# A change to a kernel

A Trainium2 kernel in raw Bass. Each change is traced through the code before it is run; then its result is given, and at the end why.

## The inputs

From the reference program:

~~~python
kernel_name = 'mk_seq_postln_d2_jaxref_r8_50f977'
~~~

The reference program's inputs, by name, type and shape:

~~~text
L0_attn_x: float32 [8, 512, 128]
L0_attn_Wq: float32 [128, 128]
L0_attn_Wm: float32 [128, 128]
L0_attn_W1: float32 [128, 256]
L0_attn_W2: float32 [256, 128]
L0_attn_g1: float32 [128]
L0_attn_b1: float32 [128]
L0_attn_g2: float32 [128]
L0_attn_b2: float32 [128]
L0_ffn_router_w: float32 [64, 128]
L0_ffn_w_gate: float32 [64, 128, 96]
L0_ffn_w_up: float32 [64, 128, 96]
L0_ffn_w_down: float32 [64, 96, 128]
L0_ffn_ws_gate_up: float32 [128, 192]
L0_ffn_ws_down: float32 [96, 128]
L1_attn_ln_w: float32 [128]
L1_attn_ln_b: float32 [128]
L1_attn_Wh: float32 [128, 512]
L1_attn_bh: float32 [512]
L1_attn_Wqk: float32 [128, 128]
L1_attn_bqk: float32 [128]
L1_attn_qk_w: float32 [4, 128]
L1_attn_qk_b: float32 [4, 128]
L1_attn_rel_table: float32 [32]
L1_attn_Wout: float32 [256, 128]
L1_attn_bout: float32 [128]
L1_ffn_Wg: float32 [8, 128]
L1_ffn_W1: float32 [8, 512, 128]
L1_ffn_b1: float32 [8, 512]
L1_ffn_Wo: float32 [128, 256]
L1_ffn_bo: float32 [128]
~~~

## The kernel

This version passes the check below. Parts that the changes do not touch are left out, as marked.

~~~python
import numpy as np
import concourse.bass as bass
from concourse import mybir
from contextlib import ExitStack
F32 = mybir.dt.float32
F32R = mybir.dt.float32r
I32 = mybir.dt.int32
U32 = mybir.dt.uint32
ALU = mybir.AluOpType
ACT = mybir.ActivationFunctionType
AX = mybir.AxisListType
P = 128
B, L, D = 8, 512, 128
T = B * L
NT = L // P
PAIRS = B // 2
EPS = 1e-5
H0, DH = 8, 16
ATTN_EPS = 1e-6
# ... lines 20 to 26 stand in the diff
STRUCK = 3.0e38
G, HID, QK = 32, 256, 128
BIAS_SCALE = float(QK) ** 0.5
NBUCKET, MAXDIST = 32, 128
E1, H1 = 8, 256
# ... lines 32 to 39 left out
def bcast_last(ap, n):
    shape = list(ap.shape) + [n]
    return ap.unsqueeze(len(shape) - 1).broadcast_to(shape)
# ... lines 43 to 61 left out
class StageA:
    N = B
    N_WEIGHTS = 10
    def __init__(self, sb, sem, where):
        self.b = b = {}
        def k(name, shape, dt=F32):
            b[name] = sb("a_" + name, shape, dt, where=where)
        k("Wq", [P, D]); k("Wm", [P, D]); k("W1", [P, 2 * D]); k("W2", [P, 2, D]); k("rw", [E0, D]); k("rwT", [P, E0])
        k("g1", [P, D]); k("g2", [P, D]); k("b12", [P, 2, D])
# ... lines 71 to 84 stand in the diff
            x1_sb x1T_mm x1T_kept lgt_mm lg_sb pick d_sb ex_sb mask_sb w_sb maskT_mm maskT_sb rank_mm key_sb""".split()}
        self.x_loaded = [sem(f"a_x_loaded{u}") for u in range(2)]
# ... lines 87 to 93 stand in the diff
    def consts(self, pool):
        g, b, s, nc = self.nc.gpsimd, self.b, self.s, self.nc
        c = [0]
        def chain(ins):
            c[0] += 1
            ins.then_inc(s["consts"], 1)
            pool.wait_ge(s["consts"], c[0])
# ... lines 101 to 105 left out
        chain(g.affine_select(out=hm, in_=hm, compare_op=ALU.is_ge, fill=0.0, base=0, pattern=[[-DH, H0], [0, DH]], channel_multiplier=1))
        chain(g.affine_select(out=hm, in_=hm, compare_op=ALU.is_ge, fill=0.0, base=DH - 1, pattern=[[DH, H0], [0, DH]], channel_multiplier=-1))
        chain(g.affine_select(out=hi, in_=hi, compare_op=ALU.is_ge, fill=0.0, base=0, pattern=[[-DH, H0]], channel_multiplier=1))
        chain(g.affine_select(out=hi, in_=hi, compare_op=ALU.is_ge, fill=0.0, base=DH - 1, pattern=[[DH, H0]], channel_multiplier=-1))
# ... lines 110 to 112 left out
        pool.wait_ge(s["weights"], 16 * self.N_WEIGHTS)
# ... lines 114 to 127 stand in the diff
    def sync_weights(self, sp, i):
# ... lines 129 to 136 left out
        for dst, src in smalls:
# ... lines 138 to 148 left out
    def store(self, sp, n):
        u, at = n % 2, self.seq(n)
# ... lines 151 to 176 left out
                g.tensor_tensor(b["rstd"][:, :], b["var"][:, :], b["eps"][:, :], ALU.add).then_inc(s["var_eps"], 1)
                pool.wait_ge(s["var_eps"], n + 1)
                g.tensor_tensor(b["rstd"][:, :], b["rstd"][:, :], b["mhalf"][:, :], ALU.pow).then_inc(s["rstd"], 1)
# ... lines 180 to 191 left out
    def act(self, act):
        a, b, s, bank = self.nc.scalar, self.b, self.s, self.bank
# ... lines 194 to 201 left out
        def square_sums(name, src, at):
            for j in range(NT):
                c = slice(j * D, (j + 1) * D)
                ins = a.activation(b[name][:, c], src[:, c], ACT.Square, scale=float(1.0 / np.sqrt(D)), accum_out=b["var"][:, at + j:at + j + 1])
            return ins
# ... lines 207 to 212 left out
        for k in range(self.N + 3):
# ... lines 214 to 237 left out
            if n < self.N:
# ... lines 239 to 241 left out
                a.copy(b["featT"][:, :], bank[1][:, :]).then_inc(s["featT_sb"], 1)
# ... lines 243 to 245 left out
            if 0 <= n < self.N:
# ... lines 247 to 253 stand in the diff
                a.activation(b[f"ex{n % 2}"][:, :], b[f"ex{n % 2}"][:, :], ACT.Exp).then_inc(s["ex_sb"], 1)
            n = k - 2
            if 0 <= n < self.N:
# ... lines 257 to 259 left out
                for j in range(NT):
                    ins = a.activation(b[f"xw{n % 2}"][:, j, 0:D], b[f"r{n % 2}"][:, j * D:(j + 1) * D], ACT.Identity,
                                       scale=b["rstd3"][:, j:j + 1], bias=b["nmu"][:, j:j + 1])
                ins.then_inc(s["x1_sb"], 1)
# ... lines 264 to 276 stand in the diff
                act.wait_ge(s["x1T_mm"], n + 1)
                a.copy(self.x1T_all[:, at * L:(at + 1) * L], bank[0][:, :]).then_inc(s["x1T_kept"], 1)
            if k + 1 < self.N:
                copy_xT(k + 1)
            if 0 <= n < self.N:
                act.wait_ge(s["lgt_mm"], n + 1)
                if n >= 2:
                    act.wait_ge(s["mask_sb"], n - 1)
                a.copy(b[f"lg{n % 2}"][:, :], bank[5][:, 0:NT * E0]).then_inc(s["lg_sb"], 1)
# ... lines 286 to 291 left out
    def dve(self, dve):
        v, b, s, bank, pair = self.nc.vector, self.b, self.s, self.bank, self.pair
        def setup():
# ... lines 295 to 298 left out
            v.tensor_scalar(b["wmu"][:, 0:3], b["wmu"][:, 0:3], 1.0 / D, None, ALU.mult).then_inc(s["setup_dve"], 1)
            dve.wait_ge(s["setup_dve"], 2)
            v.tensor_scalar(b["Wmc"][:, :], b["Wm"][:, :], b["wmu"][:, 0:1], None, ALU.subtract)
# ... lines 302 to 307 stand in the diff
            if n:
                dve.wait_ge(s["add"], 2 * n)
            v.tensor_tensor(b["g" + name][:, :].rearrange("p (j d) -> p j d", d=D), src[:, :].rearrange("p (j d) -> p j d", d=D),
                            bcast_mid(g[:, :], NT), ALU.mult).then_inc(s[f"g{name}_sb"], 1)
        for k in range(self.N + 3):
# ... lines 313 to 329 left out
            if 0 <= m < self.N:
                lg, ex = b[f"lg{m % 2}"][:, :].rearrange("p (j e) -> p j e", e=E0), b[f"ex{m % 2}"][:, :].rearrange("p (j e) -> p j e", e=E0)
                zap = b["zap"][:, :].rearrange("p (j e) -> p j e", e=E0)
# ... lines 333 to 345 left out
                v.tensor_tensor(ex, lg, bcast_last(b["top"][:, :, 0], E0), ALU.subtract).then_inc(s["d_sb"], 1)
# ... lines 347 to 360 left out
            if 0 <= m < self.N:
                dve.wait_ge(s["pick"], 5 * m + 1)
# ... lines 363 to 366 left out
            if n < self.N:
# ... lines 368 to 370 left out
                v.tensor_tensor(b["kvs"][:, 0:D], bank[7][:, 0:D], b["headmask"][:, 0:D], ALU.mult)
# ... lines 372 to 380 stand in the diff
            if 0 <= n < self.N:
                gain("m", n)
# ... lines 383 to 389 stand in the diff
                dve.wait_ge(s["pick"], 5 * m + 3)
                v.tensor_reduce(b["esum"][:, :], ex, AX.X, ALU.add).then_inc(s["pick"], 1)
                dve.wait_ge(s["pick"], 5 * m + 4)
                v.reciprocal(b["esum"][:, :], b["esum"][:, :]).then_inc(s["pick"], 1)
                dve.wait_ge(s["pick"], 5 * m + 5)
                if m >= 2:
                    dve.wait_ge(self.xw_stored[m % 2], 32 * (m // 2))
                v.tensor_tensor(b[f"xw{m % 2}"][:, :, D:ROW], ex, bcast_last(b["esum"][:, :], E0), ALU.mult).then_inc(s["w_sb"], 1)
            n = k
            if n < self.N:
# ... lines 400 to 408 left out
                for x in range(2):
# ... lines 410 to 422 stand in the diff
                dve.wait_ge(s["rstd"], n + 1)
                dve.wait_ge(s["r_step"], n + 1)
                for name, at in (("m", 0), ("l", NT)):
# ... lines 426 to 428 left out
                    for j in range(NT):
# ... lines 430 to 441 stand in the diff
            for j in range(NT):
                ins = t.transpose(dst[:, j * P:(j + 1) * P], src(j), ident[:, :])
            return ins
# ... lines 445 to 449 left out
        def setup_transposes():
            pe.wait_ge(s["weights"], 16 * self.N_WEIGHTS)
            t.transpose(bank[4][:, 0:D], b["Wm"][:, :], ident[:, :]).then_inc(s["setup_pe"], 1)
            t.transpose(bank[5][:, 0:E0], b["rw"][:, :], ident[0:E0, 0:E0]).then_inc(s["setup_pe"], 1)
# ... lines 454 to 461 left out
        for k in range(self.N + 3):
# ... lines 463 to 470 stand in the diff
                if n == 0:
# ... lines 472 to 498 left out
            if 0 <= n < self.N:
# ... lines 500 to 502 left out
                for j in range(NT):
# ... lines 504 to 517 stand in the diff
                pe.wait_ge(s["kvs_sb"], n + 1)
# ... lines 519 to 523 left out
            if 0 <= n < self.N:
                if n == self.N - 1:
                    unread(20, bank[0])
# ... lines 527 to 541 stand in the diff
                if k - 1 >= self.N:
# ... lines 543 to 555 left out
class StageC:
# ... lines 557 to 559 left out
        def k(name, shape, dt=F32):
            keep[name] = sb("c_" + name, shape, dt)
# ... lines 562 to 575 left out
        self.setup_pool = sem("c_setup_pool")
        self.act_setup = sem("c_setup_act")
# ... lines 578 to 582 left out
        def k(name, shape, dt=F32):
            b[name] = sb("c_" + name, shape, dt)
# ... lines 585 to 622 left out
        for dst, src in loads:
# ... lines 624 to 633 left out
    def setup_pool_early(self, pool):
        g, k = self.nc.gpsimd, self.k
        c = [0]
        def chain(ins):
            c[0] += 1
            ins.then_inc(self.setup_pool, 1)
            pool.wait_ge(self.setup_pool, c[0])
# ... lines 641 to 643 left out
        ins = g.tensor_scalar(k["ext"][:, G - 1:G - 1 + exact], k["rel"][:, 0:exact], BIAS_SCALE, None, ALU.mult)
# ... lines 645 to 659 left out
        chain(g.affine_select(out=k["shift"][:, 0:P - 1], in_=k["shift"][:, 0:P - 1], compare_op=ALU.not_equal, fill=-1.0, base=1 - P,
                              pattern=[[0, P - 1]], channel_multiplier=1))
# ... lines 662 to 664 left out
        self.pool_c = c
# ... lines 666 to 677 stand in the diff
        pool.wait_ge(self.act_setup, 1)
# ... lines 679 to 691 stand in the diff
        chain(g.tensor_copy(k["wg_hl"][:, 0:E1], k["wgT"][:, :]))
        chain(g.tensor_tensor(k["wg_hl"][:, E1:], k["wgT"][:, :], k["wg_hl"][:, 0:E1].bitcast(F32), ALU.subtract))
        pool.wait_ge(self.setup_skew, 16 * (1 + P // G))
        chain(g.affine_select(out=k["biasT"][:, :], in_=k["biasT"][:, :], compare_op=ALU.is_ge, fill=MASKED, base=0,
                              pattern=[[1, P]], channel_multiplier=-1))
        self.pool_done = self.pool_c[0]
    def setup_pe(self, pe):
        t, k, bank = self.nc.tensor, self.k, self.bank
        pe.wait_ge(self.setup_loaded, 16 * self.n_loads)
        pe.wait_ge(self.setup_pool, self.pool_consts)
        t.transpose(bank[3][:, 0:NROWS], k["rows"][:, :], self.ident[0:NROWS, 0:NROWS])
        t.transpose(bank[3][:, 64:64 + E1], k["wg8c"][:, :], self.ident[0:E1, 0:E1])
# ... lines 704 to 709 stand in the diff
            ins = t.matmul(dst, k["last"][:, :], k["bias_row"][:, c], start=False, stop=True)
        ins.then_inc(self.setup_cols, 1)
    def setup_act(self, act):
        a, k, bank = self.nc.scalar, self.k, self.bank
        act.wait_ge(self.setup_cols, 1)
# ... lines 715 to 723 stand in the diff
# ... lines 724 to 757 left out
    def store_out(self, sp, f, u, half):
        dst = self.out_view[f] if isinstance(f, int) else self.out_view[bass.ds(f, 1)].rearrange("o p j d -> (o p) j d")
# ... lines 760 to 764 left out
        def rstd(name, n, step, at, done, j=slice(0, NT)):
# ... lines 766 to 768 left out
            g.tensor_tensor(rs, var, k["eps"][:, j], ALU.add).then_inc(s[step], 1)
            pool.wait_ge(s[step], at)
            g.tensor_tensor(rs, rs, k["mhalf"][:, j], ALU.pow).then_inc(s[done], 1)
# ... lines 772 to 822 left out
                g.tensor_tensor(rs, var, k["eps"][:, :], ALU.add).then_inc(s["rz_step"], 1)
# ... lines 824 to 826 left out
                g.tensor_tensor(rq, rq, k["mhalf"][:, :], ALU.pow).then_inc(s["rz_step"], 1)
# ... lines 828 to 831 left out
                g.tensor_tensor(rs, rs, k["mhalf"][:, :], ALU.pow).then_inc(s["rz_step"], 1)
# ... lines 833 to 844 left out
    def act(self, act):
        a_, b, s, k, bank = self.nc.scalar, self.b, self.s, self.k, self.bank
        cols, SIG = k["cols"], ACT.Sigmoid
        X, Y, Z = bank[5], bank[6], bank[7]
# ... lines 849 to 919 left out
    def dve(self, dve):
        v, b, s, k, bank = self.nc.vector, self.b, self.s, self.k, self.bank
        cols = k["cols"]
        X, Y, Z = bank[5], bank[6], bank[7]
# ... lines 924 to 962 left out
        def norm(name, dst, src, rs, done, tiles=range(NT)):
# ... lines 964 to 1031 left out
                v.tensor_tensor(mask, b["zap"][:, :], lg, ALU.not_equal)
# ... lines 1033 to 1040 left out
                ins = v.tensor_reduce(b["esum"][:, :], t3(em), AX.X, ALU.add)
# ... lines 1042 to 1109 left out
    def pe(self, pe):
        t, b, s, k, bank = self.nc.tensor, self.b, self.s, self.k, self.bank
        X, Y, Z = bank[5], bank[6], bank[7]
        ident = self.ident
        def split3(dst, w_hi, w_lo, x_hi, x_lo, start=True, stop=True):
            t.matmul(dst, w_hi, x_hi, start=start, stop=False)
            t.matmul(dst, w_hi, x_lo, start=False, stop=False)
# ... lines 1117 to 1122 stand in the diff
            for c in range(4):
                ins = t.transpose(bank[q % 4][:, c * P:(c + 1) * P], k["w1n"][:, 4 * q + c, :], ident[:, :])
            ins.then_inc(s["w1_mm"], 1)
        pe.wait_ge(self.setup_pool, self.pool_done)
        def fill(n, dst=bank[4]):
# ... lines 1128 to 1156 left out
        def body(pe, ur, ua, r=None, a=None, f=None, t=None):
# ... lines 1158 to 1161 left out
            for q in range(2 * E1):
# ... lines 1163 to 1237 left out
                if a is not None:
# ... lines 1239 to 1251 left out
                    if q == AT["lg"]:
# ... lines 1253 to 1256 left out
                        for j in range(NT):
                            tok = slice(j * P, (j + 1) * P)
                            at = 256 + j * 2 * E1
# ... lines 1260 to 1263 left out
def build(nc, x_in, Wq, Wm, W1, W2, g1, b1, g2, b2, router_w, w_gate, w_up, w_down, ws_gate_up, ws_down,
          ln_w, ln_b, Wh, bh, Wqk, bqk, qk_w, qk_b, rel_table, Wout, bout, Wg, W1e, b1e, Wo, bo, out):
    ctx = ExitStack()
    with ctx:
        def scope():
            return ExitStack()
        def sb(name, shape, dt=F32, where=ctx):
            return where.enter_context(nc.sbuf_tensor(name, shape, dt))
        def sem(name):
            return ctx.enter_context(nc.semaphore(name))
        table = nc.dram_tensor("token_rows", (T + 1, ROW), F32, kind="Internal").ap()
        contrib = nc.dram_tensor("routed_rows", (NKEY, D), F32, kind="Internal").ap()
        ident = sb("ident", [P, P])
        base_all = sb("base_all", [P, B, NT * D])
# ... lines 1278 to 1282 left out
        C = StageC(nc, sb, sem)
        AB = scope()
        x1T_all = sb("x1T_all", [P, T], where=AB)
        y_all = x1T_all
        rows_all = sb("rows_all", [P, EP * ROW], where=AB)
        ZCOLS = 4096
# ... lines 1289 to 1296 stand in the diff
        wd_e = sb("wd_early", [F0, 2 * EP_EARLY, D], where=AB)
        wsgu_sb = sb("wsgu_sb", [P, 2 * F0], where=AB)
        wsd_sb = sb("wsd_sb", [F0, D], where=AB)
# ... lines 1300 to 1302 left out
        A = scope()
        SA = StageA(sb, sem, A)
# ... lines 1305 to 1312 left out
        bank = [pair[k // 2][:, k % 2, :] for k in range(8)]
# ... lines 1314 to 1316 left out
        s_ = {n: sem(n) for n in names}
        gathered = [sem(f"gathered{m}") for m in range(8)]
        zero_view = contrib.rearrange("(n p f) d -> n p (f d)", p=P, f=ZCOLS // D)
# ... lines 1320 to 1329 stand in the diff
            k = 2 * (pair - EP_EARLY)
            return wgu_l[:, k:k + 2], wd_l[:, k:k + 2]
        def expert_silu(act, m):
# ... lines 1333 to 1335 left out
            nc.scalar.activation(sil[m % 2][:, :], bank[2 + m % 2][0:F0, 0:P], ACT.Silu).then_inc(s_["sil_sb"], 1)
        def expert_weigh(dve, m):
            dve.wait_ge(s_["y_mm"], m + 1)
            for h in range(2):
                part = slice(h * CAP, (h + 1) * CAP)
# ... lines 1341 to 1362 left out
        C.pair = pair
        C.bank, C.ident, C.landing, C.base_all = bank, ident, landing, base_all
        C.rows_scattered, C.y_sb, C.base_sb = s_["rows_scattered"], s_["y_sb"], s_["base_sb"]
        C.first_part = [(sem_, 16 + at) for sem_, at in ((SA.x_loaded[0], 16 * (B // 2 + 1)), (SA.x_loaded[1], 16 * (B // 2)),
                                                         (SA.xw_stored[0], 32 * PAIRS), (SA.xw_stored[1], 32 * PAIRS))]
        C.skew = nc.dram_tensor("bias_rows", (G, 2 * G - 1), F32, kind="Internal").ap()
        C.contrib_view = contrib.rearrange("(b j p k) d -> b p j (k d)", j=NT, p=P, k=K0N)
        C.out_view = out.rearrange("b (j p) d -> b p j d", p=P)
        C.inputs = dict(Wq=Wq, ln_w=ln_w, ln_b=ln_b, Wh=Wh, bh=bh, Wqk=Wqk, bqk=bqk, qk_w=qk_w, qk_b=qk_b, rel_table=rel_table,
# ... lines 1372 to 1378 stand in the diff
        block = ctx.enter_context(nc.Block())
        @block.gpsimd
        def _(pool):
            g = nc.gpsimd
            count = [0]
            def chain(ins):
                count[0] += 1
                ins.then_inc(s_["pool_setup"], 1)
                pool.wait_ge(s_["pool_setup"], count[0])
            chain(g.memset(ident[:, :], 0.0))
            g.affine_select(out=ident[:, :], in_=ident[:, :], compare_op=ALU.not_equal, fill=1.0, base=0,
                            pattern=[[-1, P]], channel_multiplier=1).then_inc(s_["ident_ready"], 1)
# ... lines 1391 to 1420 stand in the diff
                g.indirect_dma_start(rows_all[:, m * ROW:(m + 1) * ROW], None, table,
                                     bass.IndirectOffsetOnAxis(ap=tok_row[:, m:m + 1], axis=0)).then_inc(gathered[m % 8], 16)
            def scatter(m):
# ... lines 1424 to 1434 stand in the diff
            SA.sync_weights(sp, dict(Wm=Wm, W1=W1, Wq=Wq, router_w=router_w, W2=W2, g1=g1, g2=g2, b1=b1, b2=b2,
# ... lines 1436 to 1438 left out
            sp.dma_start(table[T:T + 1, :], zeros[0:1, 0:ROW]).then_inc(s_["zeros_written"], 16)
            def zero(k):
                sp.dma_start(zero_view[k].rearrange("o p f -> (o p) f"), zeros).then_inc(s_["zeros_written"], 16)
# ... lines 1442 to 1472 left out
        def _(act):
            a = nc.scalar
# ... lines 1475 to 1496 stand in the diff
                if m >= 1:
# ... lines 1498 to 1501 left out
        def _(dve):
# ... lines 1503 to 1505 left out
            def step(ins):
# ... lines 1507 to 1537 stand in the diff
        def _(pe):
# ... lines 1539 to 1567 stand in the diff
                    pe.wait_ge(s_["late_weights"], 16 * 12)
                if m < EP:
                    pe.wait_ge(gathered[m % 8], 16 * (m // 8 + 1))
                    t.transpose(bank[m % 2][:, 0:P], rows_all[:, m * ROW:m * ROW + D], ident[:, :]).then_inc(s_["xgT_mm"], 1)
                if 1 <= m <= EP:
# ... lines 1573 to 1578 stand in the diff
        "L0_ffn_ws_down", "L1_attn_ln_w", "L1_attn_ln_b", "L1_attn_Wh", "L1_attn_bh", "L1_attn_Wqk", "L1_attn_bqk",
# ... lines 1580 to 1594 left out
~~~

## The check

Each version is built for the chip and then run in the instruction-level simulator with its race detector on. The run must end, and the outputs must be finite and agree with the reference within bounds. A version can fail by a data race, a semaphore race, a deadlock, NaN or inf, wrong values, a read of memory that it has not written, or a refusal by the build. The simulator fills memory that was never written with NaN and refuses most reads of bytes that still belong to an earlier tile.

## Change 1, to the kernel above

~~~diff
--- before.py
+++ after.py
@@ -20,7 +20,9 @@
 E0, K0N, F0, CAP = 64, 8, 96, 64
 EP = E0 // 2
 EP_EARLY = 12
-AHEAD = 8
+EQ = E0 // 2
+EPH = EP // 2
+EARLY_OUT = 10
 ROW = D + E0
 NKEY = T * K0N
 NEG = -3.0e38
@@ -71,14 +73,14 @@
         k("WmT", [P, D]); k("WmW1", [P, 2 * D]); k("Wmc", [P, D]); k("W2c", [P, 2, D])
         k("wmu", [P, 4]); k("headmask", [P, D + H0])
         k("tri", [P, P]); k("tri_r", [P, P], F32R); k("tok", [1, L]); k("tok_r", [1, L], F32R); k("one", [1, P]); k("one_r", [1, P], F32R)
-        k("offs", [P, PAIRS]); k("mhalf", [P, 2 * NT]); k("eps", [P, 2 * NT])
+        k("offs", [P, 2]); k("blk_r", [P, P], F32R); k("mhalf", [P, 2 * NT]); k("eps", [P, 2 * NT])
         for u in range(2):
             k(f"x{u}", [P, NT * D]); k(f"r{u}", [P, NT * D]); k(f"xw{u}", [P, NT, ROW]); k(f"ex{u}", [P, NT * E0]); k(f"lg{u}", [P, NT * E0])
         k("xT", [P, L]); k("e", [P, NT * D]); k("q", [P, NT, D + 4]); k("feat", [P, NT * D]); k("featT", [P, L])
         k("kvs", [P, D + H0]); k("z", [P, 2, 2, H0]); k("msg", [P, NT * D]); k("msgT", [P, L]); k("hT", [P, 2, L])
-        k("sqm", [P, NT * D]); k("sql", [P, NT * D]); k("gm", [P, NT * D]); k("gl", [P, NT * D]); k("var", [P, 2 * NT]); k("rstd", [P, 2 * NT])
+        k("sq", [P, NT * D]); k("gm", [P, NT * D]); k("gl", [P, NT * D]); k("var", [P, 2 * NT]); k("rstd", [P, 2 * NT])
         k("st3", [P, 6 * NT]); k("mv3", [P, 2 * NT]); k("rstd3", [P, NT]); k("nmu", [P, NT])
-        k("top", [P, NT, 8]); k("zap", [P, NT * E0]); k("mask", [P, NT, 2, E0]); k("maskT", [P, L], F32R); k("esum", [P, NT])
+        k("top", [P, NT, 8]); k("zap", [P, NT * E0]); k("mask", [P, 2, NT, 2, 4, EQ]); k("maskT", [P, 2, L], F32R); k("esum", [P, NT])
         self.s = {n: sem("a_" + n) for n in """weights consts setup_pe setup_act setup_dve
             xT_mm xT_sb q_mm negq eq q_sb feat_sb featT_mm featT_sb kv_mm kvs_sb num_mm z_step msg_sb msgT_mm msgT_sb
             hT_mm m2_mm hT_sb var_m gm_sb l_mm var_l gl_sb var_eps rstd r_half r_step add st3 mv3 rstd3_step
@@ -87,7 +89,11 @@
         self.xw_stored = [sem(f"a_xw_stored{u}") for u in range(2)]
     @staticmethod
     def seq(n):
-        return n // 2 + PAIRS * (n % 2)
+        return n // 4 + 2 * (n % 4)
+    EVENTS = {6: (0,), 7: (1,), B + 2: (2, 3)}
+    @staticmethod
+    def event(i):
+        return i // 2, i % 2
     def stored(self, eng):
         for u in range(2):
             eng.wait_ge(self.xw_stored[u], 32 * PAIRS)
@@ -114,14 +120,19 @@
         chain(g.tensor_tensor(b["b12"][:, 0, :], b["b12"][:, 0, :], b["b12"][:, 1, :], ALU.add))
         chain(g.memset(b["tri"][:, :], -1.0))
         chain(g.affine_select(out=b["tri"][:, :], in_=b["tri"][:, :], compare_op=ALU.is_ge, fill=0.0, base=0, pattern=[[1, P]], channel_multiplier=-1))
-        chain(g.memset(b["tri"][0:E0, E0:P], 0.0))
+        for q in range(3):
+            chain(g.memset(b["tri"][q * EQ:(q + 1) * EQ, (q + 1) * EQ:P], 0.0))
         chain(g.tensor_copy(b["tri_r"][:, :], b["tri"][:, :]))
+        chain(g.memset(b["tri"][:, :], 0.0))
+        for q in range(4):
+            chain(g.memset(b["tri"][q * EQ:(q + 1) * EQ, q * EQ:(q + 1) * EQ], -1.0))
+        chain(g.tensor_copy(b["blk_r"][:, :], b["tri"][:, :]))
         g.iota(b["tok"][:, :], pattern=[[-K0N, L]], base=0, channel_multiplier=0, allow_small_or_imprecise_dtypes=True)
         chain(g.memset(b["one"][:, :], 1.0))
         g.tensor_copy(b["tok_r"][:, :], b["tok"][:, :])
         chain(g.tensor_copy(b["one_r"][:, :], b["one"][:, :]))
-        for u in range(2):
-            ins = g.iota(b["offs"][u * E0:(u + 1) * E0, :], pattern=[[-K0N * L, PAIRS]], base=NKEY + 1 - K0N * L * PAIRS * u, channel_multiplier=0,
+        for u in range(4):
+            ins = g.iota(b["offs"][u * EQ:(u + 1) * EQ, :], pattern=[[-K0N * L, 2]], base=NKEY + 1 - K0N * L * 2 * u, channel_multiplier=0,
                          allow_small_or_imprecise_dtypes=True)
         chain(ins)
         self.consts_all = c[0]
@@ -247,7 +258,7 @@
                 act.wait_ge(s["m2_mm"], n + 1)
                 if n:
                     act.wait_ge(s["var_eps"], n)
-                square_sums("sqm", bank[3], 0).then_inc(s["var_m"], 1)
+                square_sums("sq", bank[3], 0).then_inc(s["var_m"], 1)
             n = k - 3
             if 0 <= n < self.N:
                 act.wait_ge(s["d_sb"], n + 1)
@@ -264,13 +275,13 @@
             n = k - 1
             if 0 <= n < self.N:
                 act.wait_ge(s["l_mm"], n + 1)
-                square_sums("sql", bank[4], NT).then_inc(s["var_l"], 1)
-            n = k - 3
-            if 0 <= n < self.N and n % 2:
-                act.wait_ge(s["maskT_mm"], n // 2 + 1)
-                if n > 1:
-                    act.wait_ge(s["key_sb"], n // 2)
-                a.copy(b["maskT"][:, :], bank[1][:, :]).then_inc(s["maskT_sb"], 1)
+                act.wait_ge(s["var_m"], n + 1)
+                square_sums("sq", bank[4], NT).then_inc(s["var_l"], 1)
+            for i in self.EVENTS.get(k, ()):
+                act.wait_ge(s["maskT_mm"], i + 1)
+                if i >= 2:
+                    act.wait_ge(s["key_sb"], 2)
+                a.copy(b["maskT"][:, i % 2, :], bank[0 if i == 3 else 1][:, :]).then_inc(s["maskT_sb"], 1)
             n = k - 2
             if 0 <= n < self.N:
                 at = self.seq(n)
@@ -302,6 +313,8 @@
             for h in range(2):
                 ins = v.tensor_scalar(b["W2c"][:, h, :], b["W2"][:, h, :], b["wmu"][:, 1 + h:2 + h], None, ALU.subtract)
             ins.then_inc(s["setup_dve"], 1)
+        def by_half(ap):
+            return ap.rearrange("p j (h e) -> p j h e", h=2)
         def gain(name, n):
             src, g = (bank[3], b["g1"]) if name == "m" else (bank[4], b["g2"])
             dve.wait_ge(s["var_" + name], n + 1)
@@ -372,9 +385,8 @@
                 v.tensor_scalar(b["kvs"][:, D:D + H0], b["headmask"][:, D:D + H0], bank[7][:, D:D + 1], None, ALU.mult).then_inc(s["kvs_sb"], 1)
             if 0 <= m < self.N:
                 dve.wait_ge(s["pick"], 5 * m + 2)
-                if m > 1:
-                    dve.wait_ge(s["maskT_mm"], m // 2)
-                v.tensor_tensor(b["mask"][:, :, m % 2, :], zap, lg, ALU.not_equal).then_inc(s["mask_sb"], 1)
+                mask = b["mask"][:, m // 4, :, :, m % 4, :]
+                v.tensor_tensor(mask, by_half(zap), by_half(lg), ALU.not_equal).then_inc(s["mask_sb"], 1)
                 if m == self.N - 1:
                     from_top()
             n = k - 1
@@ -383,7 +395,7 @@
             if 0 <= m < self.N:
                 dve.wait_ge(s["ex_sb"], m + 1)
                 dve.wait_ge(s["mask_sb"], m + 1)
-                v.tensor_tensor(ex, ex, b["mask"][:, :, m % 2, :], ALU.mult).then_inc(s["pick"], 1)
+                v.tensor_tensor(by_half(ex), by_half(ex), mask, ALU.mult).then_inc(s["pick"], 1)
             if 0 <= n < self.N:
                 gain("l", n)
             if 0 <= m < self.N:
@@ -410,13 +422,6 @@
                     ins = v.tensor_tensor(msg[:, x].rearrange("p t (h c) -> p t h c", c=DH), num[:, x, :, 0:D].rearrange("p t (h c) -> p t h c", c=DH),
                                           bcast_last(b["z"][:, x], DH), ALU.mult)
                 ins.then_inc(s["msg_sb"], 1)
-            def write_keys():
-                i = m // 2
-                if i == 0:
-                    dve.wait_ge(s["consts"], self.consts_all)
-                dve.wait_ge(s["rank_mm"], i + 1)
-                v.scalar_tensor_tensor(out=self.keyT[:, i * L:(i + 1) * L], in0=bank[2][:, :], scalar=b["offs"][:, i:i + 1],
-                                       in1=b["maskT"][:, :].bitcast(F32), op0=ALU.add, op1=ALU.mult).then_inc(s["key_sb"], 1)
             n = k - 1
             def add_norms():
                 r = b[f"r{n % 2}"]
@@ -430,12 +435,21 @@
                         c = slice(j * D, (j + 1) * D)
                         ins = v.scalar_tensor_tensor(out=r[:, c], in0=b["g" + name][:, c], scalar=b["rstd"][:, at + j:at + j + 1], in1=r[:, c], op0=ALU.mult, op1=ALU.add)
                     ins.then_inc(s["add"], 1)
-            if k < self.N and 0 <= m and m % 2:
-                write_keys()
+            if k < self.N and k in self.EVENTS:
+                self.write_keys(dve, self.EVENTS[k][0])
             if 0 <= n < self.N:
                 add_norms()
-            if k >= self.N and m < self.N and m % 2:
-                write_keys()
+            if k >= self.N and k in self.EVENTS:
+                self.write_keys(dve, self.EVENTS[k][0])
+    def write_keys(self, dve, i):
+        v, b, s, bank = self.nc.vector, self.b, self.s, self.bank
+        part, h = self.event(i)
+        if i == 0:
+            dve.wait_ge(s["consts"], self.consts_all)
+        dve.wait_ge(s["rank_mm"], i + 1)
+        at = h * 2 * L + part * L
+        v.scalar_tensor_tensor(out=self.keyT[:, at:at + L], in0=bank[6 if i == 3 else 2][:, :], scalar=b["offs"][:, part:part + 1],
+                               in1=b["maskT"][:, h, :].bitcast(F32), op0=ALU.add, op1=ALU.mult).then_inc(s["key_sb"], 1)
     def pe(self, pe):
         t, b, s, bank, pair, ident = self.nc.tensor, self.b, self.s, self.bank, self.pair, self.ident
         def transposes(dst, src):
@@ -463,8 +477,8 @@
             n = k
             if n < self.N:
                 pe.wait_ge(s["xT_sb"], n + 1)
-                if n >= 5 and n % 2:
-                    pe.wait_ge(s["key_sb"], (n - 3) // 2)
+                if n == 7:
+                    pe.wait_ge(s["key_sb"], 1)
                 for j in range(NT):
                     ins = t.matmul(bank[2][:, j * D:(j + 1) * D], b["xT"][:, j * P:(j + 1) * P], b["Wq"][:, :], start=True, stop=True)
                 ins.then_inc(s["q_mm"], 1)
@@ -504,14 +518,14 @@
                     for h in range(2):
                         ins = t.matmul(bank[4][:, j * D:(j + 1) * D], b["hT"][:, h, j * P:(j + 1) * P], b["W2c"][:, h, :], start=(h == 0), stop=(h == 1))
                 ins.then_inc(s["l_mm"], 1)
-            m = k - 3
-            if 0 <= m < self.N and m % 2:
-                if m == self.N - 1:
+            for i in self.EVENTS.get(k, ()):
+                part, h = self.event(i)
+                if i == 2:
                     unread(6, bank[1])
-                pe.wait_ge(s["mask_sb"], m + 1)
+                pe.wait_ge(s["mask_sb"], 4 * part + 4)
                 if k < self.N:
                     pe.wait_ge(s["featT_sb"], k + 1)
-                transposes(bank[1], lambda j: b["mask"][:, j, :, :].rearrange("p u e -> p (u e)")).then_inc(s["maskT_mm"], 1)
+                transposes(bank[0 if i == 3 else 1], lambda j: b["mask"][:, part, j, h, :, :].rearrange("p u e -> p (u e)")).then_inc(s["maskT_mm"], 1)
             n = k
             if n < self.N:
                 pe.wait_ge(s["featT_sb"], n + 1)
@@ -527,15 +541,21 @@
                 pe.wait_ge(s["x1_sb"], n + 1)
                 transposes(bank[0], lambda j: b[f"xw{n % 2}"][:, j, 0:D]).then_inc(s["x1T_mm"], 1)
             if k + 1 < self.N:
-                if 0 <= m and m % 2:
-                    pe.wait_ge(s["maskT_sb"], m // 2 + 1)
+                if k in self.EVENTS:
+                    pe.wait_ge(s["maskT_sb"], 1)
                 x_transpose(k + 1)
-            if 0 <= m < self.N and m % 2:
-                pe.wait_ge(s["maskT_sb"], m // 2 + 1)
-                if m == 1:
+            for i in self.EVENTS.get(k, ()):
+                part, h = self.event(i)
+                pe.wait_ge(s["maskT_sb"], i + 1)
+                if i == 0:
                     pe.wait_ge(s["consts"], self.consts_all)
-                t.matmul(bank[2][:, :], b["one_r"][:, :], b["tok_r"][:, :], start=True, stop=False)
-                t.matmul(bank[2][:, :], b["tri_r"][:, :], b["maskT"][:, :], start=False, stop=True).then_inc(s["rank_mm"], 1)
+                if i == 1:
+                    pe.wait_ge(s["key_sb"], 1)
+                rank = bank[6 if i == 3 else 2]
+                t.matmul(rank[:, :], b["one_r"][:, :], b["tok_r"][:, :], start=True, stop=False)
+                if h:
+                    t.matmul(rank[:, :], b["blk_r"][:, :], b["maskT"][:, 0, :], start=False, stop=False)
+                t.matmul(rank[:, :], b["tri_r"][:, :], b["maskT"][:, h, :], start=False, stop=True).then_inc(s["rank_mm"], 1)
             if 0 <= n < self.N:
                 at = self.seq(n)
                 pe.wait_ge(s["x1T_kept"], n + 1)
@@ -666,12 +686,8 @@
     def setup_pool_w1(self, pool):
         g, k, chain = self.nc.gpsimd, self.k, self.pool_chain
         pool.wait_ge(self.w1_loaded, 16)
-        pool.wait_ge(self.keys_written, PAIRS)
-        chain(g.tensor_copy(k["w127"][:, :], k["w1n"][:, :, D - 1]))
-        for q in range(4):
-            c = slice(8 * q, 8 * q + 8)
-            ins = g.tensor_tensor(k["w1n"][:, c, 0:D - 1], k["w1n"][:, c, 0:D - 1], bcast_last(k["w127"][:, c], D - 1), ALU.subtract)
-        chain(ins)
+        chain(g.tensor_scalar(k["w127"][:, :], k["w1n"][:, :, D - 1], -1.0, None, ALU.mult))
+        self.pool_w127 = self.pool_c[0]
     def setup_pool_scale(self, pool):
         g, k, chain = self.nc.gpsimd, self.k, self.pool_chain
         cols = k["cols"]
@@ -679,13 +695,13 @@
         g.tensor_scalar(k["shift"][:, 0:P - 1], k["shift"][:, 0:P - 1], cols[:, 0:1], None, ALU.mult)
         chain(g.tensor_copy(k["shift"][:, P - 1:P], cols[:, 1:2]))
         self.pool_shift = self.pool_c[0]
-        pool.wait_ge(self.act_setup, 2)
-        chain(g.tensor_copy(k["wh_hi"][:, :], k["whqk"][:, :]))
-        chain(g.tensor_copy(k["w1n"][:, :, D - 1], cols[:, 21:53]))
-        self.pool_w1 = self.pool_c[0]
     def setup_pool_late(self, pool):
         g, k, chain = self.nc.gpsimd, self.k, self.pool_chain
         cols = k["cols"]
+        chain(g.tensor_copy(k["w1n"][:, :, D - 1], cols[:, 21:53]))
+        pool.wait_ge(self.act_setup, 2)
+        chain(g.tensor_copy(k["wh_hi"][:, :], k["whqk"][:, :]))
+        self.pool_w1 = self.pool_c[0]
         chain(g.tensor_tensor(k["wh_lo"][:, :], k["whqk"][:, :], k["wh_hi"][:, :].bitcast(F32), ALU.subtract))
         g.tensor_scalar(k["quadw"][:, :], cols[:, 5:7], 1.0 / G, None, ALU.mult)
         g.tensor_scalar(k["quadb"][:, :], cols[:, 9:11], 1.0 / G, None, ALU.mult)
@@ -704,6 +720,8 @@
         for h in range(2):
             ins = t.transpose(bank[3][:, 128 + h * D:128 + (h + 1) * D], k["wo"][:, h * P:(h + 1) * P], self.ident[:, :])
         ins.then_inc(self.setup_cols, 1)
+    def setup_pe_fold(self, pe):
+        t, k, bank = self.nc.tensor, self.k, self.bank
         pe.wait_ge(self.setup_pool, self.pool_shift)
         for dst, c in ((bank[7][:, 0:2 * HID], slice(0, 2 * HID)), (bank[3][:, 384:384 + QK], slice(2 * HID, 2 * HID + QK))):
             t.matmul(dst, k["shift"][:, :], k["whqk"][:, c], start=True, stop=False)
@@ -715,9 +733,18 @@
         a.copy(k["cols"][:, :], bank[3][:, 0:NROWS])
         a.copy(k["wgT"][:, :], bank[3][:, 64:64 + E1])
         a.copy(k["woT"][:, :, :], bank[3][:, 128:128 + 2 * D].rearrange("p (h d) -> p h d", h=2)).then_inc(self.act_setup, 1)
+    def setup_act_fold(self, act):
+        a, k, bank = self.nc.scalar, self.k, self.bank
         act.wait_ge(self.setup_cols, 2)
         a.copy(k["whqk"][:, 0:2 * HID], bank[7][:, 0:2 * HID])
         a.copy(k["whqk"][:, 2 * HID:], bank[3][:, 384:384 + QK]).then_inc(self.act_setup, 1)
+    def setup_act_w1(self, act, part):
+        a, k = self.nc.scalar, self.k
+        act.wait_ge(self.setup_pool, self.pool_w127)
+        for c in range(4 * part, 4 * part + 4):
+            ins = a.activation(k["w1n"][:, c, 0:D - 1], k["w1n"][:, c, 0:D - 1], ACT.Identity, bias=k["w127"][:, c:c + 1])
+        if part == E1 - 1:
+            ins.then_inc(self.act_setup, 1)
     @staticmethod
     def bodies(eng, body):
         body(eng, 0, 1, r=0)
@@ -1117,6 +1144,7 @@
             return t.matmul(dst, w_lo, x_hi, start=False, stop=stop)
         pe.wait_ge(self.y_sb, EP)
         pe.wait_ge(self.setup_pool, self.pool_w1)
+        pe.wait_ge(self.act_setup, 3)
         for q in range(8):
             if q >= 4:
                 pe.wait_ge(s["w1_lo"], q - 3)
@@ -1289,8 +1317,8 @@
         zeros = rows_all[:, 0:ZCOLS]
         keyT = sb("keyT", [P, T // 2], where=AB)
         cand = sb("cand", [P, CAP], where=AB)
-        both = sb("both", [E0, 2 * CAP], where=AB)
-        slot_key = sb("slot_key", [E0, CAP], where=AB)
+        both = sb("both", [EQ, 4 * CAP], where=AB)
+        slot_key = [sb(f"slot_key{h}", [EQ, CAP], where=AB) for h in range(2)]
         dest_row = sb("dest_row", [P, EP], U32, where=AB)
         tok_row = sb("tok_row", [P, EP], U32, where=AB)
         wgu_e = sb("wgu_early", [P, 2 * EP_EARLY, 2, F0], where=AB)
@@ -1320,10 +1348,9 @@
         NZ = NKEY * D // (P * ZCOLS)
         def carve(k, cols, parts=P):
             return rows_all[0:parts, k * 512:k * 512 + cols]
-        sgs = [carve(0 + 4 * u, 512, F0) for u in range(2)]
-        sus = [carve(1 + 4 * u, 512, F0) for u in range(2)]
-        shs = [carve(2 + 4 * u, 512, F0) for u in range(2)]
-        yss = [carve(3 + 4 * u, 512) for u in range(2)]
+        sgs = [carve(6 + 3 * u, 512, F0) for u in range(2)]
+        sus = [carve(7 + 3 * u, 512, F0) for u in range(2)]
+        yss = [carve(8 + 3 * u, 512) for u in range(2)]
         def late_early(pair):
             if pair < EP_EARLY:
                 return wgu_e[:, 2 * pair:2 * pair + 2], wd_e[:, 2 * pair:2 * pair + 2]
@@ -1372,7 +1399,6 @@
                         Wout=Wout, bout=bout, Wg=Wg, W1e=W1e, b1e=b1e, Wo=Wo, bo=bo)
         SA.nc, SA.bank, SA.pair, SA.ident, SA.ident_ready = nc, bank, pair, ident, s_["ident_ready"]
         SA.x1T_all, SA.keyT = x1T_all, keyT
-        C.keys_written = SA.s["key_sb"]
         SA.x_view = x_in.rearrange("b (j p) d -> b p j d", p=P)
         SA.table_view = table[0:T, :].rearrange("(b j p) r -> b p j r", j=NT, p=P)
         SA.base_rows = base_all[:, :, :].rearrange("p b (j d) -> p b j d", d=D)
@@ -1391,30 +1417,21 @@
             g.memset(zeros, 0.0).then_inc(s_["zero_tile"], 1)
             SA.consts(pool)
             SA.pool(pool, lambda: C.setup_pool_early(pool))
-            def shared_product(n, u):
-                pool.wait_ge(s_["su_sb"], n)
-                g.tensor_tensor(shs[u], sgs[u], sus[u], ALU.mult).then_inc(s_["sh_sb"], 1)
-            def base_sum(b, n, u):
-                pool.wait_ge(s_["ysh_sb"], n)
-                dst = base_all[:, b, :] if isinstance(b, int) else base_all[:, bass.ds(b, 1), :].rearrange("p o d -> p (o d)")
-                g.tensor_tensor(dst, dst, yss[u], ALU.add).then_inc(s_["base_sb"], 1)
+            def shared_product(n):
+                u = n % 2
+                pool.wait_ge(s_["su_sb"], n + 1)
+                g.tensor_tensor(sgs[u], sgs[u], sus[u], ALU.mult).then_inc(s_["sh_sb"], 1)
+            def base_sum(n):
+                pool.wait_ge(s_["ysh_sb"], n + 1)
+                g.tensor_tensor(base_all[:, n, :], base_all[:, n, :], yss[n % 2], ALU.add).then_inc(s_["base_sb"], 1)
             C.setup_pool_w1(pool)
             C.setup_pool_scale(pool)
+            shared_product(0)
             SA.stored(pool)
-            shared_product(1, 0)
-            with pool.Fori(0, PAIRS - 1) as i:
-                shared_product(2 * i + 2, 1)
-                base_sum(2 * i, 2 * i + 1, 0)
-                shared_product(2 * i + 3, 0)
-                base_sum(2 * i + 1, 2 * i + 2, 1)
-            shared_product(B, 1)
-            base_sum(B - 2, B - 1, 0)
-            base_sum(B - 1, B, 1)
-            C.setup_pool_late(pool)
-            pool.wait_ge(s_["slot_index"], 2)
-            pool.wait_ge(SA.s["x1T_kept"], B)
-            pool.wait_ge(s_["base_sb"], B)
-            pool.wait_ge(s_["zeros_written"], 16 * (NZ + 1))
+            for n in range(1, B):
+                shared_product(n)
+                base_sum(n - 1)
+            base_sum(B - 1)
             def gather(m):
                 if m >= 8:
                     pool.wait_ge(gathered[m % 8], 16 * (m // 8))
@@ -1424,11 +1441,20 @@
                 pool.wait_ge(s_["y_sb"], m + 1)
                 g.indirect_dma_start(contrib, bass.IndirectOffsetOnAxis(ap=dest_row[:, m:m + 1], axis=0),
                                      y_all[:, m * D:(m + 1) * D], None, bounds_check=NKEY - 1, oob_is_err=False).then_inc(s_["rows_scattered"], 16)
-            for m in range(EP + AHEAD):
-                if m < EP:
-                    gather(m)
-                if m >= AHEAD:
-                    scatter(m - AHEAD)
+            pool.wait_ge(s_["zeros_written"], 16 * (NZ + 1))
+            pool.wait_ge(s_["slot_index"], 2)
+            for m in range(EPH):
+                gather(m)
+            C.setup_pool_late(pool)
+            for m in range(EARLY_OUT):
+                scatter(m)
+            pool.wait_ge(s_["base_sb"], B)
+            pool.wait_ge(s_["slot_index"], 4)
+            for m in range(EPH, EP):
+                gather(m)
+                scatter(m - EPH + EARLY_OUT)
+            for m in range(EPH + EARLY_OUT, EP):
+                scatter(m)
             C.pool(pool)
         @block.sync
         def _(sp):
@@ -1475,22 +1501,22 @@
             SA.act(act)
             C.setup_act(act)
             act.wait_ge(s_["zeros_written"], 16 * (NZ + 1))
-            def shared_up(n, u):
-                act.wait_ge(s_["sg_mm"], n)
+            def shared_up(n):
+                u = n % 2
+                act.wait_ge(s_["sg_mm"], n + 1)
                 a.activation(sgs[u], bank[4 * u][0:F0, :], ACT.Silu)
                 a.copy(sus[u], bank[4 * u + 1][0:F0, :]).then_inc(s_["su_sb"], 1)
-            def shared_down(n, u):
-                act.wait_ge(s_["ysh_mm"], n)
+            def shared_down(n):
+                u = n % 2
+                act.wait_ge(s_["ysh_mm"], n + 1)
                 a.copy(yss[u], bank[4 * u + 2][:, :]).then_inc(s_["ysh_sb"], 1)
-            shared_up(1, 0)
-            with act.Fori(0, PAIRS - 1) as i:
-                shared_up(2 * i + 2, 1)
-                shared_down(2 * i + 1, 0)
-                shared_up(2 * i + 3, 0)
-                shared_down(2 * i + 2, 1)
-            shared_up(B, 1)
-            shared_down(B - 1, 0)
-            shared_down(B, 1)
+            shared_up(0)
+            C.setup_act_fold(act)
+            for n in range(B):
+                if n + 1 < B:
+                    shared_up(n + 1)
+                C.setup_act_w1(act, n)
+                shared_down(n)
             for m in range(EP):
                 act.wait_ge(s_["xgT_mm"], m + 1)
                 a.copy(xgT[m % 2][:, :], bank[m % 2][:, 0:P]).then_inc(s_["xgT_sb"], 1)
@@ -1507,31 +1533,62 @@
                 rounds[0] += 1
                 ins.then_inc(s_["round_done"], 1)
                 dve.wait_ge(s_["round_done"], rounds[0])
+            def top_round(h, r):
+                keys, best = keyT[:, h * 2 * L:(h + 1) * 2 * L], cand[:, 8 * r:8 * r + 8]
+                step(v.max(best, keys))
+                if r < CAP // 8 - 1:
+                    step(v.match_replace(keys, best, keys, 0.0))
+            def join():
+                for u in range(4):
+                    ins = v.tensor_copy(both[:, u * CAP:(u + 1) * CAP], cand[u * EQ:(u + 1) * EQ, :])
+                step(ins)
+            def join_round(h, r):
+                best = slot_key[h][:, 8 * r:8 * r + 8]
+                step(v.max(best, both[:, :]))
+                if r < CAP // 8 - 1:
+                    step(v.match_replace(both[:, :], best, both[:, :], 0.0))
+            def slots(h):
+                v.tensor_scalar(slot_key[h][:, :], slot_key[h][:, :], -1.0, float(NKEY), ALU.mult, ALU.add).then_inc(s_["slots_sb"], 1)
+            def rows(h):
+                part = slice(h * EPH, (h + 1) * EPH)
+                dve.wait_ge(s_["slotT_mm"], h + 1)
+                pairs = bank[7 - h][0:CAP, 0:EQ].rearrange("c (m two) -> c m two", two=2)
+                v.tensor_copy(dest_row[0:CAP, part], pairs[:, :, 0])
+                v.tensor_copy(dest_row[CAP:2 * CAP, part], pairs[:, :, 1]).then_inc(s_["slot_index"], 1)
+                dve.wait_ge(s_["slot_index"], 2 * h + 1)
+                v.tensor_scalar(tok_row[:, part], dest_row[:, part], 3, None, ALU.logical_shift_right).then_inc(s_["slot_index"], 1)
+            ROUNDS = CAP // 8
+            dve.wait_ge(SA.s["key_sb"], 3)
+            for r in range(ROUNDS):
+                top_round(0, r)
+                if r == 0:
+                    SA.write_keys(dve, 3)
+            join()
+            for r in range(ROUNDS):
+                join_round(0, r)
+            slots(0)
             dve.wait_ge(SA.s["key_sb"], PAIRS)
-            for r in range(CAP // 8):
-                step(v.max(cand[:, 8 * r:8 * r + 8], keyT[:, :]))
-                if r < CAP // 8 - 1:
-                    step(v.match_replace(keyT[:, :], cand[:, 8 * r:8 * r + 8], keyT[:, :], 0.0))
-            v.tensor_copy(both[:, 0:CAP], cand[0:E0, :])
-            step(v.tensor_copy(both[:, CAP:2 * CAP], cand[E0:2 * E0, :]))
-            for r in range(CAP // 8):
-                step(v.max(slot_key[:, 8 * r:8 * r + 8], both[:, :]))
-                if r < CAP // 8 - 1:
-                    step(v.match_replace(both[:, :], slot_key[:, 8 * r:8 * r + 8], both[:, :], 0.0))
-            v.tensor_scalar(slot_key[:, :], slot_key[:, :], -1.0, float(NKEY), ALU.mult, ALU.add).then_inc(s_["slots_sb"], 1)
-            dve.wait_ge(s_["slotT_mm"], 1)
-            pairs = bank[6][0:CAP, 0:E0].rearrange("c (m two) -> c m two", two=2)
-            v.tensor_copy(dest_row[0:CAP, :], pairs[:, :, 0])
-            v.tensor_copy(dest_row[CAP:2 * CAP, :], pairs[:, :, 1]).then_inc(s_["slot_index"], 1)
-            dve.wait_ge(s_["slot_index"], 1)
-            v.tensor_scalar(tok_row[:, :], dest_row[:, :], 3, None, ALU.logical_shift_right).then_inc(s_["slot_index"], 1)
+            top_round(1, 0)
+            rows(0)
+            top_round(1, 1)
             for m in range(EP):
+                if m == 11:
+                    rows(1)
                 dve.wait_ge(s_["sil_sb"], m + 1)
                 if m >= 2:
                     dve.wait_ge(s_["y_mm"], m - 1)
                 v.tensor_tensor(hexp[m % 2][:, :], sil[m % 2][:, :], bank[2 + m % 2][0:F0, P:2 * P], ALU.mult).then_inc(s_["hexp_sb"], 1)
                 if m >= 1:
                     expert_weigh(dve, m - 1)
+                if m < 6:
+                    top_round(1, m + 2)
+                elif m < 10:
+                    if m == 6:
+                        join()
+                    join_round(1, 2 * m - 12)
+                    join_round(1, 2 * m - 11)
+                    if m == 9:
+                        slots(1)
             expert_weigh(dve, EP - 1)
             C.dve(dve)
         @block.tensor
@@ -1539,29 +1596,33 @@
             t = nc.tensor
             SA.pe(pe)
             C.setup_pe(pe)
-            pe.wait_ge(SA.s["key_sb"], PAIRS)
-            def shared_up(b, u):
-                xs = x1T_all[:, b * L:(b + 1) * L] if isinstance(b, int) else x1T_all[:, bass.ds(b * L, L)]
+            def shared_up(n):
+                u = n % 2
+                xs = x1T_all[:, n * L:(n + 1) * L]
                 t.matmul(bank[4 * u][0:F0, :], wsgu_sb[:, 0:F0], xs, start=True, stop=True)
                 t.matmul(bank[4 * u + 1][0:F0, :], wsgu_sb[:, F0:2 * F0], xs, start=True, stop=True).then_inc(s_["sg_mm"], 1)
-            def shared_down(n, u):
-                pe.wait_ge(s_["sh_sb"], n)
+            def shared_down(n):
+                u = n % 2
+                pe.wait_ge(s_["sh_sb"], n + 1)
                 for j in range(NT):
-                    ins = t.matmul(bank[4 * u + 2][:, j * D:(j + 1) * D], shs[u][:, j * P:(j + 1) * P], wsd_sb[:, :], start=True, stop=True)
+                    ins = t.matmul(bank[4 * u + 2][:, j * D:(j + 1) * D], sgs[u][:, j * P:(j + 1) * P], wsd_sb[:, :], start=True, stop=True)
                 ins.then_inc(s_["ysh_mm"], 1)
+            def slots_transpose(h):
+                pe.wait_ge(s_["slots_sb"], h + 1)
+                t.transpose(bank[7 - h][0:CAP, 0:EQ], slot_key[h][:, :], ident[0:EQ, 0:EQ]).then_inc(s_["slotT_mm"], 1)
             pe.wait_ge(SA.s["x1T_kept"], B)
-            shared_up(0, 0)
-            with pe.Fori(0, PAIRS - 1) as i:
-                shared_up(2 * i + 1, 1)
-                shared_down(2 * i + 1, 0)
-                shared_up(2 * i + 2, 0)
-                shared_down(2 * i + 2, 1)
-            shared_up(B - 1, 1)
-            shared_down(B - 1, 0)
-            shared_down(B, 1)
-            pe.wait_ge(s_["slots_sb"], 1)
+            pe.wait_ge(SA.s["key_sb"], 3)
+            shared_up(0)
+            C.setup_pe_fold(pe)
+            for n in range(B):
+                if n + 1 < B:
+                    if n == 0:
+                        pe.wait_ge(SA.s["key_sb"], PAIRS)
+                    shared_up(n + 1)
+                shared_down(n)
             pe.wait_ge(s_["ysh_sb"], B)
-            t.transpose(bank[6][0:CAP, 0:E0], slot_key[:, :], ident[0:E0, 0:E0]).then_inc(s_["slotT_mm"], 1)
+            pe.wait_ge(C.act_setup, 2)
+            slots_transpose(0)
             pe.wait_ge(s_["early_weights"], 16 * 3)
             for m in range(EP + 2):
                 if m == EP_EARLY:
@@ -1573,6 +1634,8 @@
                     expert_up(pe, m - 1)
                 if m >= 2:
                     expert_down(pe, m - 2)
+                if m == 11:
+                    slots_transpose(1)
             C.pe(pe)
 _INS = ["L0_attn_x", "L0_attn_Wq", "L0_attn_Wm", "L0_attn_W1", "L0_attn_W2", "L0_attn_g1", "L0_attn_b1", "L0_attn_g2",
         "L0_attn_b2", "L0_ffn_router_w", "L0_ffn_w_gate", "L0_ffn_w_up", "L0_ffn_w_down", "L0_ffn_ws_gate_up",
~~~

### Trace

1. Hunks in order.
 - Constants: `AHEAD` goes; `EQ`=32, `EPH`=16, `EARLY_OUT`=10 come.
 - Stage A buffers: `offs` [P,2], new `blk_r`, `sqm`/`sql` become `sq`, `mask` [P,2,4,2,4,32], `maskT` [P,2,L].
 - `seq`, `EVENTS`, `event`: new batch order, four mask events at k=6, 7, 10, 10.
 - Pool consts: four-block `tri_r`, `blk_r`, four iotas.
 - ACT: squares into `sq`; `maskT` copies per event, banks 1, 1, 1, 0.
 - DVE: mask view, `by_half`, `write_keys` as a method, `keyT` halves, banks 2, 2, 2, 6.
 - PE: q wait at n=7, event transposes, rank matmuls with `blk_r`.
 - Stage C: `w127` fold moves to ACT; setup splits into `_fold` and `_w1`; `act_setup` reaches 3.
 - Build: `both`, `slot_key[h]`, carves 6..11, in-place product, Fori loops unrolled, gathers and scatters in halves, second selection inside the expert loop, slot transposes in banks 7 and 6.

2. Batch mapping. `seq` gives 0,2,4,6,1,3,5,7 for n=0..7. With part=n//4 and u=n%4 the batch is part+2u. `offs` has base `NKEY+1 - K0N*L*2*u` and step `-K0N*L` over part, which is the same batch. `at = h*2*L + part*L` gives 0, 1024, 512, 1536 for events 0..3, so half h fills columns 1024h to 1024h+1023, exactly what `top_round(h, r)` reads.

3. Rank algebra. `tri` keeps q<=p; the three memsets clear columns to the right of each 32-row block, leaving four triangles. After the chained copy to `tri_r`, `tri` is cleared, four diagonal blocks get -1, and `blk_r` is copied. For h=1 the matmul of `blk_r` on `maskT[:, 0, :]` adds every chosen expert below 32 of the same batch. start is True on the token matmul, False on the rest, stop on the last. Rank among the chosen experts is right in both halves.

4. Mask layout. The write target is [P,4,2,32] with strides 256, 128, 1; j and h merge to one step of 128, and the passing msg product already uses three free dims. Each (part, u) is written once, so no reuse needs the removed `maskT_mm` wait. PE waits `mask_sb` 4 for events 0 and 1, and 8 for events 2 and 3; m=3 at k=6 and m=7 at k=10 supply these.

5. Does `sq` race between its two uses or across iterations? Both uses are on ACT; `act.wait_ge(s["var_m"], n + 1)` stands before the second, and the next m use waits `var_eps`, n, which consumes the var written by both. Closed.

6. `maskT` and bank reuse. k=6: PE waits `featT_sb` 7, transposes into bank 1, ACT copies slot 0, PE waits `maskT_sb` 1 before `x_transpose(7)` and the rank into bank 2. q of n=7 waits `key_sb` 1. k=7: `featT_sb` 8, bank 1, slot 1, rank in bank 2 after `key_sb` 1. k=10: ACT waits `key_sb` 2 before overwriting either slot, and `key_sb` 2 follows rank 2, the last PE reader of both. PE's rank 2 waits `maskT_sb` 3, so bank 2's earlier reader is done as well.

7. Can event 3 hit bank 0 while ACT still reads x1T there? At k=9, n=7, PE executes `pe.wait_ge(s["x1T_kept"], n + 1)`, that is 8, before k=10. Bank 6's stage A accesses are in left-out lines; by `mask_sb` 8 and `x1_sb` 8 the norm chain of n=7, which consumes them, has run.

8. After stage A on PE. `key_sb` 3 precedes `shared_up(0)`, so bank 2 is free for `shared_down(0)`. Banks 0 and 1 were released by `maskT_sb` 4 and 3. Event 3's key read of bank 6 is on DVE inside `top_round` r=0; PE waits `key_sb` PAIRS=4 before `shared_up(1)`, ahead of any write to bank 6. DVE needs only `key_sb` 3 and `rank_mm` 4 to get there, so no cycle. DVE may still read `maskT` late, but that read ends with the same `key_sb` 4 as before. The late-weight waits are left out; the totals (4 each of `maskT_mm`, `rank_mm`, `key_sb`) are unchanged.

9. Setup split. Pool: `w127`, then `act_setup` 1, then shift, then `shared_product(0)`. PE issues `shared_up(0)`, then the fold after `pool_shift`; ACT does `shared_up(0)`, then the fold copies after `setup_cols` 2. None waits on a later item. ACT's `setup_act_w1` covers c=0..31 over n=0..7 and touches columns 0..126; Pool's column 127 write comes after `base_sum(7)`, hence after `ysh_sb` 8, behind all of it. `w127` was taken before. The new bias operand is a [P,1] SBUF pointer, which the Trainium skill lists for ACTIVATE. `pe.wait_ge(self.act_setup, 3)` and `pool_w1` guard the w1 transposes. The fold's bank 7 is guarded by `act_setup` 2 before the slot transpose.

10. Is in-place `sgs` safe? PE order is up0, up1, down0, up2, down1. ACT runs `shared_down(n)`, waiting `ysh_mm` n+1, before `shared_up(n+2)`, so PE has finished reading `sgs[u]`. `yss[u]` at n=2 waits `ysh_mm` 3, from `sh_sb` 3, which Pool issues behind `base_sum(0)`, the same order as the old loop. PSUM: down(2) needs `sh_sb` 3, thus ACT's up(2), after its down(0) read of bank 2.

11. Byte overlap in `rows_all`. Gathers 0..15 cover columns 0 to 3071 (16*192); carves 6..11 cover 3072 to 6143, exactly the 32*192 width. The zeros region 0..4095 is guarded by `zeros_written` on both ACT and Pool. Gathers 16..31 wait `base_sb` 8. The dropped `x1T_kept` wait on Pool matters only for `y_all`, whose DVE writes follow `y_mm`, behind PE's shared matmuls; MATMULs complete in program order, as the Trainium skill's TensorE page says. Table rows are covered by `SA.stored(pool)`, ahead of every gather.

12. Selection. `join` copies 4 blocks of 32 partitions by 64 into `both` [32,256]. Half 1 runs rounds 0 and 1 before the loop, 2..7 at m=0..5, join at m=6, join rounds 0..7 at m=6..9, `slots(1)` at m=9. Shared `cand` and `both` are touched on DVE only, with `step` waits; half 0 finished with both.

13. Does the interleaving deadlock? PE's `slots_transpose(1)` at its m=11 needs DVE m=9, which needs `sil_sb` 10, from ACT after `gu_mm` 10 of PE m=10, and `y_mm` 9, issued by PE m=10. DVE m=11 `rows(1)` needs `slotT_mm` 2, after PE's down(9) and up(10). Pool: scatters 0..9 need `y_sb` 10, reached at DVE m=10 with gathers up to 11. Gather 16 needs `slot_index` 4 from DVE m=11. scatter(10+j) needs PE step 12+j, with gathers through 16+j issued. Scatters total 10+16+6=32. No cycle. `rows(1)` writes columns 16..31 while early DMAs use columns 0..15.

14. Space grows by about 7 KiB (mask +6, `maskT` +2, squares -2, small tables). The total cannot be formed from the printed declarations.

15. The riskiest new access is event 3: bank 6 and `maskT` read late by DVE, closed by `pe.wait_ge(SA.s["key_sb"], PAIRS)` ahead of `shared_up(1)`. No fault survived; the residue is the unseen SBUF total and left-out waits. The forecast is a pass.

Verdict before the run: it passes the check (chance of passing: 80 in 100).

### Result

The version passed the check. It also gave the right result on a Trainium2 chip.

## Why change 1 passed

A near version failed with a data race:

~~~text
PsumBankConflict: PSUM bank conflict (core 0): DVE READ(pair1) and the earlier PE WRITE(pair1) both use PSUM bank 3, partitions 0-31, and nothing orders them: the earlier instruction is PE instruction #456 and engine DVE is only synchronized with PE instructions through #447.
Prior Instruction I-6364 :  PE Matmult out=[dt.float32@pair1_set+896:[[1024, 128], [1, 128]]] in=[dt.float32@c_whqk_set+512:[[640, 128], [1, 128]], dt.float32@c_shift_set:[[128, 128], [1, 128]]] start_tensor_calc=True stop_tensor_calc=False tile_size=(128, 128) tile_position=(0, 0) 
[cut]
~~~

From that version to this one:

~~~diff
--- before.py
+++ after.py
@@ -449,5 +449,5 @@
         dve.wait_ge(s["rank_mm"], i + 1)
         at = h * 2 * L + part * L
-        v.scalar_tensor_tensor(out=self.keyT[:, at:at + L], in0=bank[3 if i == 3 else 2][:, :], scalar=b["offs"][:, part:part + 1],
+        v.scalar_tensor_tensor(out=self.keyT[:, at:at + L], in0=bank[6 if i == 3 else 2][:, :], scalar=b["offs"][:, part:part + 1],
                                in1=b["maskT"][:, h, :].bitcast(F32), op0=ALU.add, op1=ALU.mult).then_inc(s["key_sb"], 1)
     def pe(self, pe):
@@ -552,5 +552,5 @@
                 if i == 1:
                     pe.wait_ge(s["key_sb"], 1)
-                rank = bank[3 if i == 3 else 2]
+                rank = bank[6 if i == 3 else 2]
                 t.matmul(rank[:, :], b["one_r"][:, :], b["tok_r"][:, :], start=True, stop=False)
                 if h:
~~~

The weakest place is event 3's rank. DVE reads it in `write_keys(dve, 3)`, called right after `top_round(0, 0)`, while PE runs on. PE waits only `key_sb` 3 before `shared_up(0)`; `pe.wait_ge(SA.s["key_sb"], PAIRS)` comes after `C.setup_pe_fold(pe)`. Until then, only a bank that PE leaves alone is safe.

Between that rank and the wait, the printed PE writes use bank 3 (`setup_pe`), banks 0 and 1 (`shared_up(0)`), and banks 7 and 3 (fold). Bank 6 is first written again by `shared_down(1)`, after the wait. So `rank = bank[6 if i == 3 else 2]`, with the matching DVE operand, holds.

The near version kept this rank in bank 3. The message names the PE matmul of `c_shift` and `c_whqk` at `pair1_set+896`. Since 896 = 512 + 384, that is the fold's `bank[3][:, 384:384 + QK]`. The DVE reader is very likely event 3's `write_keys`. If #447 is the last rank matmul, four setup transposes, two `shared_up(0)` matmuls and two bank 7 fold matmuls put the named write at #456. The setup transposes into bank 3 are equally unordered in the printed code, though the message does not name them.

The rule comes from the message and the PSUM page: two engines on one bank and quadrant need an order.

The trace in hindsight. The forecast was right. Step 8 decided it: `key_sb` 4 stands "ahead of any write to bank 6", and recounting PE's writes confirms this. It is incomplete: the setup transposes and the fold precede that wait, and what protects the read there is that they use banks 3 and 7. Step 8 misplaces event 3's key read: `SA.write_keys(dve, 3)` is not inside `top_round` but follows `top_round(0, 0)` in the loop, which does not change its ordering argument. Step 7 on bank 6's earlier users rested on left-out lines, and so did the late-weight waits in step 8. Step 14 could not form the SBUF total; the pass settles space, and shows no conflict from those left-out lines in the simulator. The correct run on trn2 is separate evidence for the chip.

To carry over. When a PSUM result is moved so that its reader runs late, list every write the producing engine issues, setup helpers included, up to the wait that covers the reader, and check that none uses that bank.
